# A change to a kernel

A Trainium2 kernel in raw Bass. Each change is traced through the code before it is run; then its result is given, and at the end why.

## The inputs

From the reference program:

~~~python
kernel_name = 'mk_flamingo_gated_d1_seqx_r4_d6f9ee'
~~~

The reference program's inputs, by name, type and shape:

~~~text
x: float32 [16, 100, 512]
ctx_512: float32 [16, 361, 128]
g_xattn: float32 [1]
g_ffn: float32 [1]
L0_xattn_Wq: float32 [512, 512]
L0_xattn_Wkv_expand: float32 [1024, 128]
L0_xattn_Wout: float32 [512, 512]
L0_ffn_router_w: float32 [512, 8]
L0_ffn_gate_w: float32 [8, 512, 1024]
L0_ffn_up_w: float32 [8, 512, 1024]
L0_ffn_down_w: float32 [8, 1024, 512]
~~~

## The kernel

This version passes the check below. Parts that the changes do not touch are left out, as marked.

~~~python
from contextlib import ExitStack
import concourse.bass as bass
from concourse import mybir
F32 = mybir.dt.float32
F32R = mybir.dt.float32r
BF16 = mybir.dt.bfloat16
I32 = mybir.dt.int32
ALU = mybir.AluOpType
ACT = mybir.ActivationFunctionType
AX = mybir.AxisListType
P = 128
BANK = 512
EPS = 1e-5
MASKED = -3.0e38
OUT_OF_BOUNDS = 1 << 20
class Signal:
    def __init__(self, sem, per, credit=0):
        self.sem, self.per, self.credit = sem, per, credit
    def after(self, turn, count):
        return turn * self.per + (self.credit + count)
class Chain:
    def __init__(self, eng, sem):
        self.eng, self.sem, self.count = eng, sem, 0
    def add(self, ins):
        ins.then_inc(self.sem, 1)
        self.count += 1
    def settle(self):
        if self.count:
            self.eng.wait_ge(self.sem, self.count)
    def link(self, ins):
        self.add(ins)
        self.settle()
def flamingo_block(nc, x, ctx, g_xattn, g_ffn, Wq, Wkv, Wout, router_w, gate_w, up_w, down_w, out):
    B, S, H = x.shape
    L = ctx.shape[2]
    E, _, I = gate_w.shape
    HD = 32
    NH = H // HD
    T = B * S
    KC = H // P
    CB = 4
    NCH = B // CB
    CT = CB * S
    HP = P // HD
    NT = CB * KC
    SCALE = HD ** -0.5
    QB = -(-S // HD)
    LEFT = (QB - 1) * HD
    CAP = 224
    TT = 2
    TR = CAP // TT
    BLOCKS = -(-T // CAP)
    SLOTS = BLOCKS * CAP
    MORE = E * (BLOCKS - 1)
    UNITS_MAX = E + (T - E) // CAP
    NJ = 4
    JW = I // NJ
    JC = JW // P
    DEEP = 3
    KEEP = 2 * HP
    XW = H + 8
# ... lines 62 to 66 left out
    x1_rows = nc.dram_tensor("x1_rows", [T, XW], F32, kind="Internal").ap()
    x2_rows = nc.dram_tensor("x2_rows", [T, H], F32, kind="Internal").ap()
    token_table = nc.dram_tensor("token_table", [E * SLOTS, 1], I32, kind="Internal").ap()
    unit_table = nc.dram_tensor("unit_table", [UNITS_MAX, 2], I32, kind="Internal").ap()
    st = ExitStack()
    with st:
        def sb(name, shape, dt):
            return st.enter_context(nc.sbuf_tensor(name, shape, dt))
        def sem(name):
            return st.enter_context(nc.semaphore(name))
# ... lines 77 to 80 left out
        before = sb("before", [P, S], BF16)
# ... lines 82 to 122 left out
            def __init__(self, name):
                self.bn = sb(f"{name}_bn", [P, CB, 6], F32)
                self.half = sb(f"{name}_half", [P, CB], I32)
                self.mean, self.var, self.nhv, self.tmp, self.rstd, self.shift = (
                    sb(f"{name}_{k}", [P, CB], F32) for k in ("mean", "var", "nhv", "tmp", "rstd", "shift"))
# ... lines 128 to 178 left out
        gate_p, up_p = (st.enter_context(nc.psum_tensor(f"{k}_banks", [P, JC, BANK], F32)) for k in ("gate", "up"))
        banks = ([gate_p[:, 0], gate_p[:, 1], up_p[:, 0], up_p[:, 1]] +
                 [st.enter_context(nc.psum_tensor(f"bank{i}", [P, BANK], F32)) for i in range(4, 8)])
        score_b, turn_b, out_b, misc_b = banks[0:4], banks[4:6], banks[6], banks[7]
        class Part:
            def __init__(self, number, first, stop, bank):
# ... lines 185 to 199 left out
        first_token_b, first_context_b = (banks[7], *banks[1:4]), banks[6]
        row_b, first_b, router_mean_b = score_b[0], turn_b, misc_b[:, CT + 2 * CB * E + 2 * E:CT + 2 * CB * E + 3 * E]
        early = xn
        in_unit = pT[:].rearrange("p a j s -> p (a j s)")[:, 0:CB * CAP].rearrange("p (i t q) -> p i t q", i=CB, t=TT)
# ... lines 204 to 288 left out
        CONSTS = 24
# ... lines 290 to 304 left out
            def load_chunk(c):
                sp.wait_ge(xn_done.sem, xn_done.after(c, 0))
                for rows in (slice(0, 96), slice(96, S)):
                    sp.dma_start(xt[rows], x_chunk[c][rows]).then_inc(xt_loaded.sem, 16)
            def load_context(c):
                sp.wait_ge(cT_ready.sem, cT_ready.after(c, 0))
                sp.dma_start(ctx_t[0:S], ctx_chunk[bass.ds(c, 1)].rearrange("c s i d -> (c s) i d")).then_inc(ctx_loaded.sem, 16)
            def load_residual(c, i):
                sp.wait_ge(x1_done.sem, x1_done.after(c, i - 1))
                sp.dma_start(xr[0:S, i % 2, :], xf[bass.ds(c * CT + i * S, S), :]).then_inc(xr_loaded[i % 2].sem, 16)
            def store_x1(c):
                sp.wait_ge(x1_done.sem, x1_done.after(c, CB))
                sp.dma_start(x1_rows[bass.ds(c * CT, CT), 0:H].rearrange("(i s) d -> s i d", s=S), x1[0:S, :, 0:H]
                             ).then_inc(x1_stored.sem, 16)
            def store_x2(c):
                sp.wait_ge(x2_done.sem, x2_done.after(c, CB))
                sp.dma_start(x2_rows[bass.ds(c * CT, CT), :].rearrange("(i s) d -> s i d", s=S), x2[0:S]).then_inc(x2_stored.sem, 16)
# ... lines 322 to 340 left out
            def load_weights(e, u, j, w):
                s = j % 2
                part = slice(j * JW, (j + 1) * JW)
                src = (gate_w[bass.ds(e, 1), :, part], up_w[bass.ds(e, 1), :, part], down_w[bass.ds(e, 1), part, :])[w]
                sp.wait_ge(w_lo[w].sem, w_lo[w].after(u, j - 1))
                sp.dma_start(raw[:, s, w, :].rearrange("p (k n) -> p k n", k=KC if w < 2 else JC),
                             src.rearrange("e (k p) n -> p (e k) n", p=P)).then_inc(raw_loaded[w][s].sem, 16)
            def load_step(e, u, j):
                for w in range(3):
                    load_weights(e, u, j, w)
# ... lines 351 to 422 left out
            def root(ln, b=slice(0, CB)):
                return nc.gpsimd.tensor_tensor(ln.rstd[0:S, b], ln.var[0:S, b], minus_half[0:S, b], ALU.pow)
            def root_first(h):
                pool.wait_ge(ln1_ready.sem, h + 1)
                root(norm1, slice(2 * h, 2 * h + 2)).then_inc(root1_done.sem, 1)
            def normalise(dst, src, ln, i):
                return nc.gpsimd.tensor_scalar(dst[0:S, i, :], src[0:S, i, 0:H], ln.mean[0:S, i:i + 1],
                                               ln.rstd[0:S, i:i + 1], ALU.add, ALU.mult)
            def root_tokens(c):
                pool.wait_ge(ln1_ready.sem, ln1_ready.after(c, 1))
                root(norm1).then_inc(root1_done.sem, 1)
            def normalise_tokens(c, i):
                if c == 0 and i % 2 == 0:
                    pool.wait_ge(root1_done.sem, i // 2 + 1)
                if c and i == 0:
                    pool.wait_ge(root1_done.sem, root1_done.after(c, 1))
                if c:
                    pool.wait_ge(xT_ready.sem, xT_ready.after(c - 1, i + 1))
                normalise(xn, xt, norm1, i).then_inc(xn_done.sem, 1)
            def scale_probs(c, n):
                pool.wait_ge(inv_done.sem, inv_done.after(c, n + 1))
                pool.wait_ge(pT_ready.sem, pT_ready.after(c, n + 1 - DEEP))
                nc.gpsimd.tensor_tensor(pn[0:S, (c * NT + n) % DEEP], pr[0:S, n % 2], inv[0:S, n % HP].unsqueeze(2).to_broadcast([S, HP, S]),
                                        ALU.mult).then_inc(probs.sem, 1)
            def root_chunk(c):
                pool.wait_ge(ln2_ready.sem, ln2_ready.after(c, 1))
                root(norm2).then_inc(root2_done.sem, 1)
            def normalise_rows(c, i):
                if i == 0:
                    pool.wait_ge(root2_done.sem, root2_done.after(c, 1))
                    pool.wait_ge(x2_stored.sem, x2_stored.after(c, 0))
                normalise(x2, x1, norm2, i).then_inc(x2_done.sem, 1)
            def root_rows(part):
                b = part.batches
                pool.wait_ge(last_var_ready, part.number + 1)
                nc.gpsimd.tensor_tensor(norm2.rstd[0:S, b], norm2.var[0:S, b], minus_half[0:S, b], ALU.pow).then_inc(last_root_done, 1)
            def clear_early(c):
                pool.wait_ge(xT_ready.sem, xT_ready.after(c, CB))
                nc.gpsimd.memset(early[0:TR, 0:TT, :], 0.0).then_inc(early_cleared, 1)
            def gather_early(c):
                pool.wait_ge(early_cleared, 1)
                pool.wait_ge(x2_stored.sem, x2_stored.after(c, 0))
                pool.wait_ge(early_loaded, 16)
                pool.sem_inc(wait_passed, 1)
                for t in range(TT):
                    nc.gpsimd.indirect_dma_start(early[0:TR, t, :], None, x2_rows[0:T - CT, :],
                                                 bass.IndirectOffsetOnAxis(ap=idx_now[0:TR, t:t + 1], axis=0),
                                                 bounds_check=T - CT - 1, oob_is_err=False).then_inc(early_gathered, 16)
            def scatter_row(part, i):
                nc.gpsimd.indirect_dma_start(token_table, bass.IndirectOffsetOnAxis(ap=part.slot_i[0:S, i:i + 1], axis=0),
                                             part.tok_i[0:S, i:i + 1], None).then_inc(tok_scattered.sem, 16)
            def scatter_tokens(c, part):
                if c == 0:
                    pool.wait_ge(tok_scattered.sem, tok_scattered.after(0, 0))
                pool.wait_ge(slots_done.sem, slots_done.after(c, part.number + 1))
                pool.sem_inc(wait_passed, 1)
                for i in range(part.first, part.stop):
                    scatter_row(part, i)
            def scatter_token(c, part, i):
                if i == 0:
                    pool.wait_ge(slots_done.sem, slots_done.after(c, part.number + 1))
                    pool.sem_inc(wait_passed, 1)
                scatter_row(part, i)
            def store_scale(c, part):
                nc.gpsimd.dma_start(x1_rows[bass.ds(c * CT, CT), H:XW].rearrange("(i s) d -> s i d", s=S), part.scale[0:S]
                                    ).then_inc(tok_scattered.sem, 16)
# ... lines 489 to 603 left out
            def gather_tokens(u):
                for t in range(TT):
                    nc.gpsimd.indirect_dma_start(xg[0:TR, t, :], None, x2_rows,
                                                 bass.IndirectOffsetOnAxis(ap=idx_next[0:TR, t:t + 1], axis=0),
                                                 bounds_check=T - 1, oob_is_err=False).then_inc(xg_loaded.sem, 16)
            def load_next(base, u):
                pool.wait_ge(g_lo_done.sem, g_lo_done.after(u, 0))
                nc.gpsimd.dma_start(idx_next[0:TR], token_table[bass.ds(base, CAP), :].rearrange("(p t) o -> p (t o)", p=TR)
                                    ).then_inc(idx_next_loaded.sem, 16)
            def take_next(u):
                pool.wait_ge(idx_next_loaded.sem, idx_next_loaded.after(u - 1, 16))
                pool.sem_inc(wait_passed, 1)
                gather_tokens(u)
            def gather_next(base, u):
                load_next(base, u)
                take_next(u)
            def gather_now(base, u):
                nc.gpsimd.dma_start(idx_now[0:TR], token_table[bass.ds(base, CAP), :].rearrange("(p t) o -> p (t o)", p=TR)
                                    ).then_inc(idx_now_loaded.sem, 16)
                pool.wait_ge(idx_now_loaded.sem, idx_now_loaded.after(u, 16))
                pool.sem_inc(wait_passed, 1)
                for t in range(TT):
                    nc.gpsimd.indirect_dma_start(x1g[0:TR, t, :], None, x1_rows,
                                                 bass.IndirectOffsetOnAxis(ap=idx_now[0:TR, t:t + 1], axis=0),
                                                 bounds_check=T - 1, oob_is_err=False).then_inc(x1g_loaded.sem, 16)
            def send_rows(u):
                for t in range(TT):
                    pool.wait_ge(rows_done.sem, rows_done.after(u, t + 1))
                    pool.sem_inc(wait_passed, 1)
                    nc.gpsimd.indirect_dma_start(of, bass.IndirectOffsetOnAxis(ap=idx_now[0:TR, t:t + 1], axis=0),
                                                 rows[0:TR, t, :], None, bounds_check=T - 1,
                                                 oob_is_err=False).then_inc(rows_sent.sem, 16)
            def wait_sent(u):
                pool.wait_ge(rows_sent.sem, rows_sent.after(u, 16 * TT))
                pool.sem_inc(unit_sent.sem, 1)
            def first_slot(u):
                return pool.value_load(units[0:1, bass.ds(u * 2 + 1, 1)], min_val=0, max_val=slot_max)
# ... lines 641 to 671 left out
        def _(act):
            def copy(dst, src):
                return nc.scalar.activation(dst, src, ACT.Copy)
            for s in (exp_done, silu_done, h_hi_done):
                act.sem_inc(s.sem, s.credit)
            def split_weights(n):
                act.wait_ge(w_turned, n + 1)
                dst = wq_hi[:, n, :] if n < KC else wkv_hi[:, (n - 4) * 512:(n - 3) * 512] if n < 6 else wo_hi[:, n - 6, :]
                copy(dst, weight_b[n][:]).then_inc(w_hi_done, 1)
            def split_token(c, i, bank=misc_b):
                act.wait_ge(xT_ready.sem, xT_ready.after(c, i + 1))
                copy(tokens_hi[c % 2][:, :, i * S:(i + 1) * S],
                     bank[:, 0:KC * S].rearrange("p (k s) -> p k s", k=KC)).then_inc(x_hi_done.sem, 1)
            def split_context(c, bank=misc_b):
                act.wait_ge(cT_ready.sem, cT_ready.after(c, 1))
                copy(context_hi[c % 2], bank[:, 0:CT]).then_inc(c_hi_done.sem, 1)
            def keep_keys(c, m):
                act.wait_ge(k_ready.sem, k_ready.after(c, m + 1))
                copy(keys[c % 2][:, m, :], (misc_b if c else score_b[m % 2 * 2])[:, 0:CT]).then_inc(k_done.sem, 1)
            def keep_queries(c, m):
                act.wait_ge(q_ready.sem, q_ready.after(c, m + 1))
                nc.scalar.activation(queries[c % 2][:, m, :], (misc_b if c else score_b[m % 2 * 2 + 1])[:, 0:CT], ACT.Copy,
                                     scale=SCALE).then_inc(q_done.sem, 1)
            def keep_values(c, i):
                act.wait_ge(v_ready.sem, v_ready.after(c, i + 1))
                copy(v[0:S, i].rearrange("p h d -> p (h d)"), (out_b if i else turn_b[0])[0:S, :]).then_inc(v_done.sem, 1)
            def split_output(c, i):
                act.wait_ge(o_ready.sem, o_ready.after(c, i + 1))
                act.wait_ge(y_ready.sem, y_ready.after(c, i))
                copy(ao_hi[:], out_b[:, 0:KC * S].rearrange("p (k s) -> p k s", k=KC)).then_inc(ao_hi_done.sem, 1)
            def keep_normed(c, i, bank=misc_b):
                act.wait_ge(x2T_ready.sem, x2T_ready.after(c, i + 1))
                copy(x2T[:, :, i * S:(i + 1) * S],
                     bank[:, 0:KC * S].rearrange("p (k s) -> p k s", k=KC)).then_inc(x2T_copied.sem, 1)
            def exp_logits(c):
                act.wait_ge(logits_ready.sem, logits_ready.after(c, 1))
                nc.scalar.activation(ex_t[:], whole.logits, ACT.Exp, scale=-1.0).then_inc(ex_t_done.sem, 1)
            def exponentials(c, n):
                act.wait_ge(max_done.sem, max_done.after(c, n + 1))
                act.wait_ge(probs.sem, probs.after(c, n - 2 + 1))
                for h in range(KC):
                    ins = nc.scalar.activation(pr[0:S, n % 2, h, :], score_b[n % HP][0:S, h * S:(h + 1) * S], ACT.Exp,
                                               bias=nmx[0:S, n % HP, h:h + 1],
                                               accum_out=tot[0:S, n % HP, h:h + 1])
                ins.then_inc(exp_done.sem, 1)
            def norm_rows(c, part):
                act.wait_ge(ln2_ready.sem, ln2_ready.after(c, part.number + 1))
                act.wait_ge(x2_stored.sem, x2_stored.after(c, 0))
                for i in range(part.first, part.stop):
                    nc.scalar.activation(x2[0:S, i, :], x1[0:S, i, 0:H], ACT.Identity, bias=norm2.shift[0:S, i:i + 1],
                                         scale=norm2.rstd[0:S, i:i + 1]).then_inc(x2_done.sem, 1)
            def exp_rows(c, part):
                act.wait_ge(last_root_done, part.number + 1)
                act.wait_ge(logits_ready.sem, logits_ready.after(c, part.stop))
                for i in range(part.first, part.stop):
                    ins = nc.scalar.activation(ex[0:S, i], part.ex_b[i], ACT.Exp, scale=norm2.rstd[0:S, i:i + 1])
                ins.then_inc(ex_done.sem, 1)
            def split_first(h):
                act.wait_ge(gT_ready.sem, gT_ready.after(0, h + 1))
                copy(x_hi[:, 2 * h:2 * h + 2, 0:CAP], first_b[h][:, 0:2 * CAP].rearrange("p (k s) -> p k s", k=2)
                     ).then_inc(g_hi_done.sem, 1)
# ... lines 733 to 749 left out
            split_token(0, 3, first_token_b[3])
            split_context(0, first_context_b)
            split_weights(4)
            split_weights(5)
# ... lines 754 to 776 left out
            exponentials(0, 3)
            split_context(1)
            keep_values(0, 1)
            keep_keys(1, 0)
# ... lines 781 to 811 left out
            exponentials(1, 3)
            split_context(2)
            keep_values(1, 0)
            split_output(0, 3)
# ... lines 816 to 854 left out
            exponentials(2, 3)
            split_context(3)
            split_output(1, 3)
            keep_keys(3, 0)
# ... lines 859 to 932 left out
            def split_tokens(u):
                for t in range(TT):
                    act.wait_ge(gT_ready.sem, gT_ready.after(u, t + 1))
                    copy(x_hi[:, :, t * TR:(t + 1) * TR], xT_b[t][:, 0:KC * TR].rearrange("p (k s) -> p k s", k=KC)
                         ).then_inc(g_hi_done.sem, 1)
# ... lines 938 to 975 left out
        def _(dve):
            chain = Chain(dve, dve_chain)
            link = chain.link
            def lo_part(dst, src, hi):
                return nc.vector.tensor_tensor(dst, src, hi.bitcast(F32), ALU.subtract)
# ... lines 981 to 1000 left out
            def split_weights(n):
                dve.wait_ge(w_hi_done, n + 1)
                hi, lo = ((wq_hi[:, n, :], wq_lo[:, n, :]) if n < KC else
                          (wkv_hi[:, (n - 4) * 512:(n - 3) * 512], wkv_lo[:, (n - 4) * 512:(n - 3) * 512]) if n < 6 else
                          (wo_hi[:, n - 6, :], wo_lo[:, n - 6, :]))
                lo_part(lo, weight_b[n][:], hi).then_inc(w_lo_done, 1)
            def stats(c, i):
                if c:
                    dve.wait_ge(xt_loaded.sem, xt_loaded.after(c, 32))
                    dve.wait_ge(xn_done.sem, xn_done.after(c, 0))
                else:
                    dve.wait_ge(first_loaded[i // 2], 32)
                chain.add(nc.vector.bn_stats(norm1.bn[0:S, i, :], xt[0:S, i, :]))
            def split_token(c, i, bank=misc_b):
                dve.wait_ge(x_hi_done.sem, x_hi_done.after(c, i + 1))
                r = slice(i * S, (i + 1) * S)
                lo_part(tokens_lo[c % 2][:, :, r], bank[:, 0:KC * S].rearrange("p (k s) -> p k s", k=KC),
                        tokens_hi[c % 2][:, :, r]).then_inc(x_lo_done.sem, 1)
            def split_context(c, bank=misc_b):
                dve.wait_ge(c_hi_done.sem, c_hi_done.after(c, 1))
                lo_part(context_lo[c % 2], bank[:, 0:CT], context_hi[c % 2]).then_inc(c_lo_done.sem, 1)
# ... lines 1022 to 1033 left out
            def rows_stats(c, i):
                dve.wait_ge(x1_done.sem, x1_done.after(c, i + 1))
                chain.add(nc.vector.bn_stats(norm2.bn[0:S, i, :], x1[0:S, i, 0:H]))
            def low_output(c, i):
                dve.wait_ge(ao_hi_done.sem, ao_hi_done.after(c, i + 1))
                lo_part(ao_lo[:], out_b[:, 0:KC * S].rearrange("p (k s) -> p k s", k=KC), ao_hi[:]).then_inc(ao_lo_done.sem, 1)
            def split(u, j, w):
                s = j % 2
                dve.wait_ge(w_hi[w].sem, w_hi[w].after(u, j + 1))
                hi, lo = (gu_hi[:, s, w], gu_lo[:, s, w]) if w < 2 else (dn_hi[:, s], dn_lo[:, s])
                lo_part(lo, raw[:, s, w, :].rearrange("p (k n) -> p k n", k=KC if w < 2 else JC), hi).then_inc(w_lo[w].sem, 1)
# ... lines 1045 to 1075 left out
            CHOOSE_STEPS = 10
# ... lines 1077 to 1093 left out
            PLACE_STEPS = 6
            def settled(step, c, part, k):
                chain.settle()
                step(c, part, k)
            def first_rows_var(c):
                chain.settle()
                for part in range(4):
                    norm_step(norm2, part, last_parts[0].batches)
                chain.settle()
                dve.sem_inc(last_var_ready, 1)
            def first_rows_shift(c):
                dve.wait_ge(last_root_done, 1)
                norm_step(norm2, 5, last_parts[0].batches)
                chain.settle()
                dve.sem_inc(ln2_ready.sem, 1)
            def centre_router():
                dve.wait_ge(small_loaded, 48)
                dve.wait_ge(mean_ready, 1)
                nc.vector.tensor_tensor(router_c[:], router_mean_b.unsqueeze(1).to_broadcast([P, KC, E]), router[:], ALU.subtract
                                        ).then_inc(router_centred, 1)
            def choose_rows(c, part):
                if part.number == 0:
                    chain.add(nc.vector.tensor_copy(toks[1][0:S], tok_f[0:S]))
                for k in range(7):
                    settled(choose, c, part, k)
                if part.number:
                    chain.add(nc.vector.tensor_tensor(late_first[0:S], cand[0:S, CB - 1, 0:1], best[0:S, CB - 1:CB], ALU.is_equal))
                choose(c, part, 7)
            def place_rows(c, part, begin, end):
                for k in range(begin, end):
                    settled(place, c, part, k)
            def in_first_unit(c):
                chain.settle()
                dve.wait_ge(o_ready.sem, o_ready.after(c, CB))
                for i in range(CB - 1):
                    nc.vector.tensor_scalar(in_unit[0:S, i].rearrange("p t q -> p (t q)"),
                                            slot_of[0:S].rearrange("p t q -> p (t q)"), slot_f[0:S, i:i + 1], None,
                                            ALU.is_equal).then_inc(in_unit_done, 1)
# ... lines 1132 to 1138 left out
                link(nc.vector.tensor_tensor(tmp, even_mean, odd_mean, ALU.subtract))
                chain.add(nc.vector.tensor_scalar(var, var, 1.0 / H, EPS, ALU.mult, ALU.add))
                link(nc.vector.scalar_tensor_tensor(out=tmp, in0=tmp, scalar=0.25, in1=tmp, op0=ALU.mult, op1=ALU.mult))
                link(nc.vector.tensor_tensor(var, var, tmp, ALU.add))
                dve.sem_inc(last_var_ready, 1)
            def late_shift(c):
                i = CB - 1
                mean, rstd, shift = (t[0:S, i:i + 1] for t in (norm2.mean, norm2.rstd, norm2.shift))
                dve.wait_ge(last_root_done, 2)
                link(nc.vector.scalar_tensor_tensor(out=shift, in0=mean, scalar=-0.5, in1=rstd, op0=ALU.mult, op1=ALU.mult))
                dve.sem_inc(ln2_ready.sem, 1)
            def late_in_first_unit(c):
                part = last_parts[1]
                dve.wait_ge(rank_ready.sem, rank_ready.after(c, 2))
                link(nc.vector.tensor_tensor(late_slot[0:S], part.rank[:, 0, 0:1], next_slot[0:S, 0:1], ALU.add))
                nc.vector.tensor_scalar(in_unit[0:S, CB - 1].rearrange("p t q -> p (t q)"), slot_of[0:S].rearrange("p t q -> p (t q)"),
                                        late_slot[0:S, 0:1], late_first[0:S, 0:1], ALU.is_equal, ALU.mult).then_inc(in_unit_done, 1)
            def unit_names():
                dve.wait_ge(consts, CONSTS)
                chain.settle()
                link(nc.vector.tensor_tensor(picked[0:MORE], thr[0:MORE], ident[0:MORE, 0:MORE], ALU.mult))
                link(nc.vector.tensor_reduce(u_rank[0:MORE], picked[0:MORE], AX.X, ALU.add))
                link(nc.vector.tensor_copy(unit_row[0:MORE, 1:2], u_rank[0:MORE]))
                link(nc.vector.tensor_tensor(valid[0:MORE], ident[0:MORE, 0:MORE].rearrange("p (e k) -> p e k", e=E),
                                             rev_e[0:MORE].unsqueeze(2).to_broadcast([MORE, E, BLOCKS - 1]), ALU.mult))
                link(nc.vector.tensor_reduce(u_valid[0:MORE], valid[0:MORE].rearrange("p e k -> p (e k)"), AX.X, ALU.add))
                link(nc.vector.tensor_scalar(unit_row[0:MORE, 0:1], u_valid[0:MORE], -1.0, float(E), ALU.mult, ALU.add))
            def unit_counts():
                chain.settle()
                link(nc.vector.tensor_tensor(valid[0:MORE], next_slot[0:MORE].unsqueeze(2).to_broadcast([MORE, E, BLOCKS - 1]),
                                             thr[0:MORE].rearrange("p (e k) -> p e k", e=E), ALU.is_gt))
                vflat = valid[0:MORE].rearrange("p e k -> p (e k)")
                link(nc.vector.tensor_reduce(u_count[0:MORE], vflat, AX.X, ALU.add))
                link(nc.vector.tensor_copy(more_units[0:MORE], u_count[0:MORE]))
                link(nc.vector.tensor_tensor(picked[0:MORE], vflat, earlier[0:MORE], ALU.mult))
                link(nc.vector.tensor_reduce(u_rank[0:MORE], picked[0:MORE], AX.X, ALU.add))
                link(nc.vector.tensor_tensor(picked[0:MORE], vflat, ident[0:MORE, 0:MORE], ALU.mult))
                link(nc.vector.tensor_reduce(u_valid[0:MORE], picked[0:MORE], AX.X, ALU.add))
                link(nc.vector.tensor_scalar(u_valid[0:MORE], u_valid[0:MORE], -float(OUT_OF_BOUNDS), float(E + OUT_OF_BOUNDS),
                                             ALU.mult, ALU.add))
                link(nc.vector.tensor_tensor(u_rank[0:MORE], u_rank[0:MORE], u_valid[0:MORE], ALU.add))
                nc.vector.tensor_copy(u_slot[0:MORE], u_rank[0:MORE]).then_inc(rows_known, 1)
            def split_first(h):
                dve.wait_ge(g_hi_done.sem, g_hi_done.after(0, h + 1))
                lo_part(x_lo[:, 2 * h:2 * h + 2, 0:CAP], first_b[h][:, 0:2 * CAP].rearrange("p (k s) -> p k s", k=2),
                        x_hi[:, 2 * h:2 * h + 2, 0:CAP]).then_inc(g_lo_done.sem, 1)
            def row_max(c, n):
                if n % HP == 0:
                    dve.wait_ge(s_ready.sem, s_ready.after(c, n // HP + 1))
                nc.vector.tensor_reduce(nmx[0:S, n % HP], score_b[n % HP][0:S, 0:KC * S].rearrange("p (h s) -> p h s", h=KC),
                                        AX.X, ALU.max, negate=True).then_inc(max_done.sem, 1)
            def inverse(c, n):
                dve.wait_ge(exp_done.sem, exp_done.after(c, n + 1))
                dve.wait_ge(probs.sem, probs.after(c, n + 1 - HP))
                nc.vector.reciprocal(inv[0:S, n % HP], tot[0:S, n % HP]).then_inc(inv_done.sem, 1)
            def keep_turned(c, n):
                dve.wait_ge(pT_ready.sem, pT_ready.after(c, n + 1))
                dve.wait_ge(o_ready.sem, o_ready.after(c, n // HP - 1))
                nc.vector.tensor_copy(pT[0:S, n % KEEP], turn_b[n % 2][0:S, 0:KC * S].rearrange("p (h s) -> p h s", h=KC)
                                      ).then_inc(pT_copied.sem, 1)
            def first_norm(h, part):
                if part < 5:
                    norm_step(norm1, part, slice(2 * h, 2 * h + 2))
                else:
                    chain.settle()
                    dve.sem_inc(ln1_ready.sem, 1)
            def tokens_norm(c, part):
                if part < 5:
                    norm_step(norm1, part)
                else:
                    chain.settle()
                    dve.sem_inc(ln1_ready.sem, 1)
            def rows_norm(c, part):
                if part < 5:
                    norm_step(norm2, part)
                else:
                    chain.settle()
                    dve.sem_inc(ln2_ready.sem, 1)
            stats(0, 0)
            stats(0, 1)
            first_norm(0, 0)
            stats(0, 2)
            stats(0, 3)
            first_norm(0, 1)
            first_norm(0, 2)
            first_norm(0, 3)
            first_norm(0, 4)
            first_norm(0, 5)
            first_norm(1, 0)
            first_norm(1, 1)
            first_norm(1, 2)
            first_norm(1, 3)
            first_norm(1, 4)
            first_norm(1, 5)
            split_weights(0)
            split_weights(1)
            split_weights(2)
            split_weights(3)
            split_token(0, 0, first_token_b[0])
            split_token(0, 1, first_token_b[1])
            split_token(0, 2, first_token_b[2])
            split_token(0, 3, first_token_b[3])
            split_context(0, first_context_b)
            split_weights(4)
            split_weights(5)
            split_weights(6)
            stats(1, 0)
            stats(1, 1)
            stats(1, 2)
            stats(1, 3)
            tokens_norm(1, 0)
            tokens_norm(1, 1)
            tokens_norm(1, 2)
            tokens_norm(1, 3)
            tokens_norm(1, 4)
            tokens_norm(1, 5)
            split_weights(7)
            split_weights(8)
            split_weights(9)
            split_token(1, 0)
            split_token(1, 1)
            split_token(1, 2)
            row_max(0, 0)
            row_max(0, 1)
            row_max(0, 2)
            stats(2, 0)
            inverse(0, 0)
            row_max(0, 3)
            stats(2, 1)
            stats(2, 2)
            inverse(0, 1)
            split_token(1, 3)
            stats(2, 3)
            inverse(0, 2)
            tokens_norm(2, 0)
            tokens_norm(2, 1)
            keep_turned(0, 0)
            inverse(0, 3)
            split_context(1)
            tokens_norm(2, 2)
            tokens_norm(2, 3)
            tokens_norm(2, 4)
            tokens_norm(2, 5)
            row_max(0, 4)
            row_max(0, 5)
            row_max(0, 6)
            row_max(0, 7)
            inverse(0, 4)
            keep_turned(0, 1)
            keep_turned(0, 2)
            inverse(0, 5)
            keep_turned(0, 3)
            keep_turned(0, 4)
            keep_turned(0, 5)
            split_token(2, 0)
            inverse(0, 6)
            low_output(0, 0)
            inverse(0, 7)
            row_max(0, 8)
            row_max(0, 9)
            row_max(0, 10)
            row_max(0, 11)
            inverse(0, 8)
            inverse(0, 9)
            keep_turned(0, 6)
            keep_turned(0, 7)
            inverse(0, 10)
            residual(0, 0)
            split_token(2, 1)
            row_max(0, 12)
            rows_stats(0, 0)
            row_max(0, 13)
            row_max(0, 14)
            inverse(0, 11)
            inverse(0, 12)
            low_output(0, 1)
            keep_turned(0, 8)
            stats(3, 0)
            stats(3, 1)
            stats(3, 2)
            stats(3, 3)
            split_token(2, 2)
            split_token(2, 3)
            keep_turned(0, 9)
            keep_turned(0, 10)
            row_max(0, 15)
            inverse(0, 13)
            keep_turned(0, 11)
            residual(0, 1)
            rows_stats(0, 1)
            keep_turned(0, 12)
            tokens_norm(3, 0)
            tokens_norm(3, 1)
            tokens_norm(3, 2)
            inverse(0, 14)
            inverse(0, 15)
            row_max(1, 0)
            row_max(1, 1)
            keep_turned(0, 13)
            low_output(0, 2)
            row_max(1, 2)
            tokens_norm(3, 3)
            inverse(1, 0)
            keep_turned(0, 14)
            keep_turned(0, 15)
            inverse(1, 1)
            tokens_norm(3, 4)
            row_max(1, 3)
            residual(0, 2)
            rows_stats(0, 2)
            inverse(1, 2)
            inverse(1, 3)
            tokens_norm(3, 5)
            split_context(2)
            low_output(0, 3)
            row_max(1, 4)
            row_max(1, 5)
            row_max(1, 6)
            keep_turned(1, 0)
            row_max(1, 7)
            inverse(1, 4)
            inverse(1, 5)
            keep_turned(1, 1)
            keep_turned(1, 2)
            residual(0, 3)
            inverse(1, 6)
            rows_stats(0, 3)
            rows_norm(0, 0)
            rows_norm(0, 1)
            inverse(1, 7)
            rows_norm(0, 2)
            rows_norm(0, 3)
            rows_norm(0, 4)
            rows_norm(0, 5)
            keep_turned(1, 3)
            split_token(3, 0)
            row_max(1, 8)
            row_max(1, 9)
            row_max(1, 10)
            row_max(1, 11)
            low_output(1, 0)
            keep_turned(1, 4)
            inverse(1, 8)
            inverse(1, 9)
            keep_turned(1, 5)
            split_token(3, 1)
            inverse(1, 10)
            inverse(1, 11)
            residual(1, 0)
            keep_turned(1, 6)
            keep_turned(1, 7)
            row_max(1, 12)
            row_max(1, 13)
            row_max(1, 14)
            row_max(1, 15)
            keep_turned(1, 8)
            low_output(1, 1)
            keep_turned(1, 9)
            keep_turned(1, 10)
            inverse(1, 12)
            split_token(3, 2)
            residual(1, 1)
            keep_turned(1, 11)
            inverse(1, 13)
            rows_stats(1, 0)
            rows_stats(1, 1)
            keep_turned(1, 12)
            low_output(1, 2)
            inverse(1, 14)
            inverse(1, 15)
            split_token(3, 3)
            keep_turned(1, 13)
            row_max(2, 0)
            row_max(2, 1)
            row_max(2, 2)
            settled(choose, 0, whole, 0)
            keep_turned(1, 14)
            inverse(2, 0)
            row_max(2, 3)
            keep_turned(1, 15)
            settled(choose, 0, whole, 1)
            settled(choose, 0, whole, 2)
            settled(choose, 0, whole, 3)
            inverse(2, 1)
            settled(choose, 0, whole, 4)
            settled(choose, 0, whole, 5)
            settled(choose, 0, whole, 6)
            residual(1, 2)
            keep_turned(2, 0)
            keep_turned(2, 1)
            rows_stats(1, 2)
            split_context(3)
            low_output(1, 3)
            row_max(2, 4)
            settled(choose, 0, whole, 7)
            inverse(2, 2)
            inverse(2, 3)
            row_max(2, 5)
            row_max(2, 6)
            row_max(2, 7)
            settled(choose, 0, whole, 8)
            settled(choose, 0, whole, 9)
            settled(place, 0, whole, 0)
            settled(place, 0, whole, 1)
            settled(place, 0, whole, 2)
            settled(place, 0, whole, 3)
            settled(place, 0, whole, 4)
# ... lines 1446 to 1616 left out
            def split_tokens(u):
                for t in range(TT):
                    dve.wait_ge(g_hi_done.sem, g_hi_done.after(u, t + 1))
                    lo_part(x_lo[:, :, t * TR:(t + 1) * TR], xT_b[t][:, 0:KC * TR].rearrange("p (k s) -> p k s", k=KC),
                            x_hi[:, :, t * TR:(t + 1) * TR]).then_inc(g_lo_done.sem, 1)
# ... lines 1622 to 1650 left out
            def finish(u, t):
                if t == 0:
                    dve.wait_ge(x1g_loaded.sem, x1g_loaded.after(u, 16 * TT))
                    dve.wait_ge(unit_sent.sem, unit_sent.after(u, 0))
                    dve.wait_ge(y_done.sem, y_done.after(u, 1))
                else:
                    dve.wait_ge(dn_done.sem, dn_done.after(u, NJ))
                nc.vector.scalar_tensor_tensor(out=rows[0:TR, t, :], in0=y_b[t][0:TR, :], scalar=x1g[0:TR, t, H:H + 1],
                                               in1=x1g[0:TR, t, 0:H], op0=ALU.mult, op1=ALU.add).then_inc(rows_done.sem, 1)
# ... lines 1660 to 1674 left out
        def _(pe):
            def three(dst, a, b, first, last):
                nc.tensor.matmul(dst, a[0], b[0], start=first, stop=False)
                nc.tensor.matmul(dst, a[0], b[1], start=False, stop=False)
                return nc.tensor.matmul(dst, a[1], b[0], start=False, stop=last)
            for s in (cT_ready, pT_ready, o_ready, y_ready, gu_ready, dn_done):
                pe.sem_inc(s.sem, s.credit)
            pe.wait_ge(consts, 12)
            def warm(n, bank=misc_b):
                for _ in range(n):
                    nc.tensor.transpose(bank[:, 0:P], ident[:], ident[:])
# ... lines 1686 to 1698 left out
            def turn_chunk(c, i, bank=misc_b, first=False):
                pe.wait_ge(xn_done.sem, xn_done.after(c, i + 1))
                if first:
                    if i:
                        pe.wait_ge(w_lo_done, i + 1)
                for k in range(KC):
                    ins = nc.tensor.transpose(bank[:, k * S:(k + 1) * S], xn[0:S, i, k * P:(k + 1) * P], ident[0:S, 0:S])
                ins.then_inc(xT_ready.sem, 1)
            def turn_context(c, bank=misc_b):
                pe.wait_ge(ctx_loaded.sem, ctx_loaded.after(c, 16))
                for i in range(CB):
                    ins = nc.tensor.transpose(bank[:, i * S:(i + 1) * S], ctx_t[0:S, i, :], ident[0:S, 0:S])
                ins.then_inc(cT_ready.sem, 1)
# ... lines 1712 to 1732 left out
            def values(c, i):
                if i == 0:
                    pe.wait_ge(pT_copied.sem, pT_copied.after(c, -1))
                else:
                    pe.wait_ge(x1_done.sem, x1_done.after(c, i - 1))
                r = slice(i * S, (i + 1) * S)
                three((out_b if i else turn_b[0])[0:S, :], (context_hi[c % 2][:, r], context_lo[c % 2][:, r]), (wkv_hi[:, H:2 * H], wkv_lo[:, H:2 * H]),
                      True, True).then_inc(v_ready.sem, 1)
            def mask_scores(c, i):
# ... lines 1742 to 1755 left out
            def scores(c, i):
                t = slice(i * S, (i + 1) * S)
                for m in range(KC):
                    for r in range(HP):
                        p = slice(r * HD, (r + 1) * HD)
                        ins = nc.tensor.matmul(score_b[r][0:S, m * S:(m + 1) * S], queries[c % 2][p, m, t], keys[c % 2][p, m, t], start=False,
                                               stop=m == KC - 1, tile_position=(r * HD, 0), skip_group_check=True)
                ins.then_inc(s_ready.sem, 1)
            def turn_probs(c, n):
# ... lines 1765 to 1771 left out
                for h in range(HP):
                    ins = nc.tensor.transpose(turn_b[n % 2][0:S, h * S:(h + 1) * S], pn[0:S, (c * NT + n) % DEEP, h, :], ident[0:S, 0:S])
                ins.then_inc(pT_ready.sem, 1)
            def weigh(c, i):
# ... lines 1776 to 1784 left out
            def project_part(c, i, k):
                if k == 0:
                    pe.wait_ge(ao_lo_done.sem, ao_lo_done.after(c, i + 1))
                ins = three(out_b[0:S, :], (ao_hi[:, k, :], ao_lo[:, k, :]), (wo_hi[:, k, :], wo_lo[:, k, :]),
                            k == 0, k == KC - 1)
                if k == KC - 1:
                    ins.then_inc(y_ready.sem, 1)
            def turn_normed(c, i, bank=misc_b):
                pe.wait_ge(x2_done.sem, x2_done.after(c, i + 1))
                for k in range(KC):
                    ins = nc.tensor.transpose(bank[:, k * S:(k + 1) * S], x2[0:S, i, k * P:(k + 1) * P], ident[0:S, 0:S])
                ins.then_inc(x2T_ready.sem, 1)
            def route(c):
                pe.wait_ge(x2T_copied.sem, x2T_copied.after(c, CB))
                if c == 0:
                    pe.wait_ge(router_widened, 1)
                for k in range(KC):
                    for i in range(CB):
                        ins = nc.tensor.matmul(whole.logits[i * HD:(i + 1) * HD, :], router_wide[:, k, :],
                                               x2T[:, k, i * S:(i + 1) * S], start=k == 0, stop=k == KC - 1,
                                               tile_position=(0, i * HD), skip_group_check=True)
                ins.then_inc(logits_ready.sem, 1)
            def turn_logits(c):
                pe.wait_ge(ex_t_done.sem, ex_t_done.after(c, 1))
                pe.sem_inc(pe_wait_passed, 1)
                nc.tensor.transpose(whole.turned, ex_t[:], ident[:]).then_inc(ex_ready.sem, 1)
            def rank(c, part):
                pe.wait_ge(hot_done.sem, hot_done.after(c, part.number + 1))
                nc.tensor.matmul(part.rank_from[part.first], before[0:S, :], hot[0:S, part.batches].rearrange("p i e -> p (i e)"),
                                 start=True, stop=False, skip_group_check=True)
                for i in range(part.first, part.stop - 1):
                    nc.tensor.matmul(part.rank_from[i + 1], ones[0:S, :],
                                     hot[0:S, i:i + 1, :].to_broadcast([S, part.stop - 1 - i, E]), start=False, stop=False,
                                     skip_group_check=True)
                for i in range(part.first, part.stop):
                    ins = nc.tensor.matmul(part.total, ones[0:S, :], hot[0:S, i, :], start=False,
                                           stop=i == part.stop - 1, skip_group_check=True)
                ins.then_inc(rank_ready.sem, 1)
            def router_mean(c):
                pe.wait_ge(small_loaded, 48)
                for k in range(KC):
                    ins = nc.tensor.matmul(router_mean_b, mean_of[:], router[:, k, :], start=k == 0, stop=k == KC - 1,
                                           skip_group_check=True)
                ins.then_inc(mean_ready, 1)
            def turn_row(c, i):
                pe.wait_ge(x1_done.sem, x1_done.after(c, i + 1))
                if i:
                    pe.wait_ge(x2T_copied.sem, x2T_copied.after(c, i))
                else:
                    pe.wait_ge(exp_done.sem, exp_done.after(c, NT - HP + 1))
                for k in range(KC):
                    ins = nc.tensor.transpose(row_b[:, k * S:(k + 1) * S], x1[0:S, i, k * P:(k + 1) * P], ident[0:S, 0:S])
                ins.then_inc(x2T_ready.sem, 1)
            def route_row(c, i):
                pe.wait_ge(x2T_copied.sem, x2T_copied.after(c, i + 1))
                part = last_parts[0] if i < last_parts[0].stop else last_parts[1]
                if i == 0:
                    pe.wait_ge(router_centred, 1)
                    pe.wait_ge(exp_done.sem, exp_done.after(c, NT - HP + 2))
                elif i == CB - 1:
                    pe.wait_ge(exp_done.sem, exp_done.after(c, NT))
                for k in range(KC):
                    ins = nc.tensor.matmul(part.ex_b[i], x2T[:, k, i * S:(i + 1) * S], router_c[:, k, :],
                                           start=k == 0, stop=k == KC - 1, skip_group_check=True)
                ins.then_inc(logits_ready.sem, 1)
            def turn_early(c, t):
                if t == 0:
                    pe.wait_ge(early_gathered, 16 * TT)
                for k in range(KC):
                    col = k % 2 * CAP + t * TR
                    ins = nc.tensor.matmul(first_b[k // 2][:, col:col + TR], early[0:TR, t, k * P:(k + 1) * P], ident[0:TR, 0:TR],
                                           start=False, stop=t == TT - 1, is_transpose=True, skip_group_check=True)
                    if t == TT - 1 and k % 2 == 1:
                        ins.then_inc(gT_ready.sem, 1)
            def keep_warm(n):
                for _ in range(n):
                    nc.tensor.matmul(misc_b[:, 0:H], wo_hi[:, 0, 0:P], wo_hi[:, 1, :], start=True, stop=True, skip_group_check=True)
            def gather_late(c, i):
                pe.wait_ge(in_unit_done, i + 1)
                pe.wait_ge(x2_done.sem, x2_done.after(c, i + 1))
                if i == 0:
                    pe.wait_ge(pT_copied.sem, pT_copied.after(c, NT))
                for k in range(KC):
                    col = k % 2 * CAP
                    nc.tensor.matmul(first_b[k // 2][:, col:col + CAP], x2[0:S, i, k * P:(k + 1) * P],
                                     in_unit[0:S, i].rearrange("p t q -> p (t q)"), start=i == 0 and k % 2 == 0,
                                     stop=False, skip_group_check=True)
            warm(36)
            turn_weights(0)
            turn_weights(1)
            turn_weights(2)
            turn_weights(3)
            turn_context(0, first_context_b)
            turn_chunk(0, 0, first_token_b[0], True)
            turn_chunk(0, 1, first_token_b[1], True)
            turn_chunk(0, 2, first_token_b[2], True)
            turn_chunk(0, 3, first_token_b[3], True)
            turn_weights(4)
            turn_weights(5)
            query_part(0, 0, 0)
            query_part(0, 0, 1)
            query_part(0, 0, 2)
            query_part(0, 0, 3)
            key_tile(0, 0)
            turn_weights(6)
            query_part(0, 1, 0)
            turn_weights(7)
            turn_weights(8)
            turn_weights(9)
            key_tile(0, 1)
            key_tile(0, 2)
            query_part(0, 1, 1)
            query_part(0, 1, 2)
            query_part(0, 1, 3)
            query_part(0, 2, 0)
            key_tile(0, 3)
            query_part(0, 2, 1)
            query_part(0, 2, 2)
            pe.wait_ge(w_lo_done, 7)
            values(0, 0)
            pe.wait_ge(w_lo_done, 10)
            turn_chunk(1, 0)
            query_part(0, 2, 3)
            query_part(0, 3, 0)
            query_part(0, 3, 1)
            pe.wait_ge(x_lo_done.sem, x_lo_done.after(1, 1))
            turn_chunk(1, 1)
            query_part(0, 3, 2)
            query_part(0, 3, 3)
            pe.wait_ge(x_lo_done.sem, x_lo_done.after(1, 2))
            turn_chunk(1, 2)
            mask_scores(0, 0)
            scores(0, 0)
            pe.wait_ge(x_lo_done.sem, x_lo_done.after(1, 3))
            turn_chunk(1, 3)
            pe.wait_ge(w_lo_done, 10)
            warm(36, turn_b[1])
            pe.wait_ge(x_lo_done.sem, x_lo_done.after(1, 4))
            turn_context(1)
            values(0, 1)
            warm(6, turn_b[1])
            turn_probs(0, 0)
            mask_scores(0, 1)
            scores(0, 1)
            pe.wait_ge(c_lo_done.sem, c_lo_done.after(1, 1))
            key_tile(1, 0)
            turn_probs(0, 1)
            turn_probs(0, 2)
            pe.wait_ge(k_done.sem, k_done.after(1, 1))
            query_part(1, 0, 0)
            query_part(1, 0, 1)
            query_part(1, 0, 2)
            query_part(1, 0, 3)
            turn_probs(0, 3)
            turn_probs(0, 4)
            turn_probs(0, 5)
            weigh(0, 0)
            pe.wait_ge(q_done.sem, q_done.after(1, 1))
            turn_chunk(2, 0)
            mask_scores(0, 2)
            scores(0, 2)
            pe.wait_ge(x_lo_done.sem, x_lo_done.after(2, 1))
            key_tile(1, 1)
            project_part(0, 0, 0)
            project_part(0, 0, 1)
            turn_probs(0, 6)
            turn_probs(0, 7)
            pe.wait_ge(k_done.sem, k_done.after(1, 2))
            query_part(1, 1, 0)
            query_part(1, 1, 1)
            project_part(0, 0, 2)
            project_part(0, 0, 3)
            query_part(1, 1, 2)
            query_part(1, 1, 3)
            values(0, 2)
            pe.wait_ge(q_done.sem, q_done.after(1, 2))
            turn_chunk(2, 1)
            mask_scores(0, 3)
            scores(0, 3)
            pe.wait_ge(x_lo_done.sem, x_lo_done.after(2, 2))
            key_tile(1, 2)
            weigh(0, 1)
            turn_probs(0, 8)
            pe.wait_ge(k_done.sem, k_done.after(1, 3))
            query_part(1, 2, 0)
            query_part(1, 2, 1)
            query_part(1, 2, 2)
            query_part(1, 2, 3)
            turn_probs(0, 9)
            turn_probs(0, 10)
            pe.wait_ge(q_done.sem, q_done.after(1, 3))
            turn_chunk(2, 2)
            project_part(0, 1, 0)
            project_part(0, 1, 1)
            pe.wait_ge(x_lo_done.sem, x_lo_done.after(2, 3))
            turn_chunk(2, 3)
            project_part(0, 1, 2)
            project_part(0, 1, 3)
            pe.wait_ge(x_lo_done.sem, x_lo_done.after(2, 4))
            key_tile(1, 3)
            turn_probs(0, 11)
            turn_probs(0, 12)
            pe.wait_ge(k_done.sem, k_done.after(1, 4))
            query_part(1, 3, 0)
            query_part(1, 3, 1)
            query_part(1, 3, 2)
            query_part(1, 3, 3)
            values(0, 3)
            mask_scores(1, 0)
            scores(1, 0)
            weigh(0, 2)
            turn_probs(0, 13)
            turn_probs(0, 14)
            pe.wait_ge(q_done.sem, q_done.after(1, 4))
            turn_context(2)
            turn_probs(0, 15)
            project_part(0, 2, 0)
            project_part(0, 2, 1)
            project_part(0, 2, 2)
            project_part(0, 2, 3)
            values(1, 0)
            weigh(0, 3)
            mask_scores(1, 1)
            scores(1, 1)
            pe.wait_ge(c_lo_done.sem, c_lo_done.after(2, 1))
            key_tile(2, 0)
            turn_probs(1, 0)
            turn_probs(1, 1)
            project_part(0, 3, 0)
            project_part(0, 3, 1)
            project_part(0, 3, 2)
            project_part(0, 3, 3)
            turn_probs(1, 2)
            pe.wait_ge(k_done.sem, k_done.after(2, 1))
            query_part(2, 0, 0)
            turn_probs(1, 3)
            query_part(2, 0, 1)
            query_part(2, 0, 2)
            query_part(2, 0, 3)
            values(1, 1)
            pe.wait_ge(q_done.sem, q_done.after(2, 1))
            turn_chunk(3, 0)
            mask_scores(1, 2)
            scores(1, 2)
            pe.wait_ge(x_lo_done.sem, x_lo_done.after(3, 1))
            key_tile(2, 1)
            weigh(1, 0)
            turn_probs(1, 4)
            pe.wait_ge(k_done.sem, k_done.after(2, 2))
            query_part(2, 1, 0)
            query_part(2, 1, 1)
            query_part(2, 1, 2)
            turn_probs(1, 5)
            query_part(2, 1, 3)
            turn_probs(1, 6)
            project_part(1, 0, 0)
            pe.wait_ge(q_done.sem, q_done.after(2, 2))
            turn_chunk(3, 1)
            project_part(1, 0, 1)
            project_part(1, 0, 2)
            project_part(1, 0, 3)
            pe.wait_ge(x_lo_done.sem, x_lo_done.after(3, 2))
# ... lines 2047 to 2281 left out
            def turn_tokens(u):
                pe.wait_ge(xg_loaded.sem, xg_loaded.after(u, 16 * TT))
                pe.wait_ge(g_lo_done.sem, g_lo_done.after(u, 0))
                for t in range(TT):
                    for k in range(KC):
                        ins = nc.tensor.transpose(xT_b[t][:, k * TR:(k + 1) * TR], xg[0:TR, t, k * P:(k + 1) * P], ident[0:TR, 0:TR])
                    ins.then_inc(gT_ready.sem, 1)
# ... lines 2289 to 2346 left out
_INS = ["x", "ctx_512", "g_xattn", "g_ffn", "L0_xattn_Wq", "L0_xattn_Wkv_expand", "L0_xattn_Wout", "L0_ffn_router_w",
        "L0_ffn_gate_w", "L0_ffn_up_w", "L0_ffn_down_w"]
def kernel(**inputs):
# ... lines 2350 to 2354 left out
    for name in _INS:
        a = np.ascontiguousarray(inputs[name])
        arrays[f"in_{name}"] = a
        args.append(nc.dram_tensor(f"in_{name}", a.shape, mybir.dt.from_np(a.dtype), kind="ExternalInput").ap())
    out = nc.dram_tensor("out_x", inputs["x"].shape, F32, kind="ExternalOutput").ap()
# ... lines 2360 to 2363 left out
~~~

## The check

Each version is built for the chip and then run in the instruction-level simulator with its race detector on. The run must end, and the outputs must be finite and agree with the reference within bounds. A version can fail by a data race, a semaphore race, a deadlock, NaN or inf, wrong values, a read of memory that it has not written, or a refusal by the build. The simulator fills memory that was never written with NaN and refuses most reads of bytes that still belong to an earlier tile. The race detector takes semaphore waits and drains, with what follows from them, as order. Queue order serves between TensorE's matmuls and transposes, except in the row-tile case below; on another engine it does not order a compute instruction's write after an earlier compute instruction's read, whatever the distance. It also counts as data races, when nothing orders them, two engines on one PSUM bank and 32-partition quadrant, reads included; two matmuls from different row tiles of one tiling mode into one bank and quadrant; and two Pool instructions in which different Q7 cores both read or both write the same 16 partitions, the cores being counted from each operand's start partition. A wait on an engine's compute instruction covers its earlier compute instructions. Most reads of SBUF or PSUM bytes last written under another tensor's name are refused, padding included.

## Change 1, to the kernel above

~~~diff
--- before.py
+++ after.py
@@ -1261,20 +1261,20 @@
             row_max(0, 0)
             row_max(0, 1)
             row_max(0, 2)
+            split_token(1, 3)
             stats(2, 0)
             inverse(0, 0)
             row_max(0, 3)
+            split_context(1)
             stats(2, 1)
             stats(2, 2)
             inverse(0, 1)
-            split_token(1, 3)
             stats(2, 3)
             inverse(0, 2)
             tokens_norm(2, 0)
             tokens_norm(2, 1)
             keep_turned(0, 0)
             inverse(0, 3)
-            split_context(1)
             tokens_norm(2, 2)
             tokens_norm(2, 3)
             tokens_norm(2, 4)
@@ -1315,9 +1315,9 @@
             keep_turned(0, 8)
             stats(3, 0)
             stats(3, 1)
+            split_token(2, 2)
             stats(3, 2)
             stats(3, 3)
-            split_token(2, 2)
             split_token(2, 3)
             keep_turned(0, 9)
             keep_turned(0, 10)
@@ -1918,7 +1918,7 @@
             pe.wait_ge(x_lo_done.sem, x_lo_done.after(1, 3))
             turn_chunk(1, 3)
             pe.wait_ge(w_lo_done, 10)
-            warm(36, turn_b[1])
+            warm(18, turn_b[1])
             pe.wait_ge(x_lo_done.sem, x_lo_done.after(1, 4))
             turn_context(1)
             values(0, 1)
~~~

### Trace

1. The hunks, in order.
   - DVE, around `row_max(0, 2)`: `split_token(1, 3)` moves from after `inverse(0, 1)` to before `stats(2, 0)`. It waits on x_hi_done, reads misc_b and tokens_hi[1], writes tokens_lo[1], and increments x_lo_done.
   - Same hunk: `split_context(1)` moves from after `inverse(0, 3)` to between `row_max(0, 3)` and `stats(2, 1)`. It waits on c_hi_done, reads misc_b and context_hi[1], writes context_lo[1], and increments c_lo_done.
   - DVE: `split_token(2, 2)` moves ahead of `stats(3, 2)` and `stats(3, 3)`, with the same buffers at chunk parity 0.
   - PE: `warm(36, turn_b[1])` becomes `warm(18, turn_b[1])`, 18 fewer transposes into bank 5.

2. New DVE order of the first region: row_max(0,0), (0,1), (0,2); split_token(1,3); stats(2,0); inverse(0,0); row_max(0,3); split_context(1); stats(2,1); stats(2,2); inverse(0,1); stats(2,3); inverse(0,2); and so on. A DVE wait blocks everything behind it, since the Trainium skill gives VectorE a strict FIFO. The question for each moved split is what its wait needs, and whether that needs something now behind it.

3. `split_token(1, 3)` waits `x_hi_done.after(1, 4)`, which ACT's split_token(1,3) gives after `xT_ready.after(1, 4)`. PE's `turn_chunk(1, 3)` supplies that, behind `x_lo_done.after(1, 3)`, which DVE's split_token(1,2) has already met. The PE side is free. On ACT the call lies in the omitted lines 754 to 776. If it stands after exponentials(0,2), the loop through inverse(0,0) would already close here. That order is not printed, so nothing is decided from this move.

4. `split_context(1)` waits `c_hi_done.after(1, 1)`. Chunk 1's increment is ACT's `split_context(1)`: `copy(context_hi[c % 2], bank[:, 0:CT]).then_inc(c_hi_done.sem, 1)`. The ACT program prints `exponentials(0, 3)` on the line directly before `split_context(1)`. ScalarE is strict FIFO too, so the copy cannot issue until exponentials(0,3) has passed its waits.

5. What does exponentials(0,3) need? With n = 3:
   - `act.wait_ge(max_done.sem, max_done.after(c, n + 1))` wants 4 row maxima. row_max(0,3) stands before DVE's split_context(1), so this one can be met.
   - `act.wait_ge(probs.sem, probs.after(c, n - 2 + 1))` wants count 2 past the credit. Only `scale_probs` is shown incrementing probs, once per call, so scale_probs(0,0) and scale_probs(0,1) must both complete. The reason is visible: pr has two slots (`n % 2`), and slot 1 still holds the exponentials of n = 1.

6. scale_probs(0,1) on Pool opens with `pool.wait_ge(inv_done.sem, inv_done.after(c, n + 1))`, which is count 2 for n = 1. The increments come from DVE's `nc.vector.reciprocal(...).then_inc(inv_done.sem, 1)`. inverse(0,0) stands before split_context(1) and gives the first. The second is inverse(0,1), which now stands after split_context(1).

7. The loop by value:
   - DVE sits at c_hi_done for chunk 1, with inv_done at 1 past its credit.
   - Pool sits in scale_probs(0,1), wanting 2.
   - ACT sits in exponentials(0,3), with probs at 1 past its credit and wanting 2.
   - ACT's split_context(1) is behind that, so c_hi_done never rises.

   Could a credit open it? `after` returns `turn * self.per + (self.credit + count)`, so any credit is added on the waiting side as well. In the old order inverse(0,1) ran before split_context(1), and this ring did not exist.

8. Are there other ways to raise c_hi_done to that level? The other ACT split_context calls printed are chunk 0, earlier, and chunks 2 and 3, later on the same queue. The wait for turn 1 is above what chunk 0 gives. The ring stays closed.

9. `split_token(2, 2)`: the skipped stats(3,2) and stats(3,3) feed tokens_norm(3,0), which is far behind. The stats(3,0) call still in front already waits on `xt_loaded` and `xn_done` for chunk 3. ACT's split of (2,2) hangs on turn_chunk(2,2), not on those statistics. No chain count is taken between them, because split_token uses no Chain, and tokens_norm still follows all four stats.

10. `warm(18, turn_b[1])`: these results have no shown reader, no semaphore is attached, and the `w_lo_done` wait in front stays. Later writers of bank 5 are TensorE transposes in queue order. The shorter burst changes timing only.

11. PSUM for the earlier splits: `pe.wait_ge(x_lo_done.sem, x_lo_done.after(1, 4))` still guards turn_context(1), and `c_lo_done.after(2 - 1, 1)` still guards key_tile(1,0). No new overlap on misc_b arises from the moves themselves.

12. Weighing: the ring DVE split_context(1) → ACT exponentials(0,3) → Pool scale_probs(0,1) → DVE inverse(0,1) is closed on every schedule by printed lines. A similar ring from split_token(1,3) is possible, but its ACT position is omitted, and it would end the same way. The forecast is that the engines stall in chunk 0, batch 0, and the run never ends.

Verdict before the run: it deadlocks (chance of passing: 3 in 100).

### Result

The version deadlocked.

~~~text
DeadlockException: Deadlock detected!
simulate(): machine quiescent with 17 timeline(s) still parked — deadlock:
  Core 0: PL waits for DVE, DVE waits for ACT, ACT waits for PL.
  The program has branches, so an instruction said to be still to come may never run.
  Core 0: PL is stuck at I-322 (EventSemaphore, just before kernel.py:445): inv_done (Sem134) is 1 and must be >= 2. DVE I-1887 (Reciprocal, kernel.py:1193) would add 1, but comes 6 instructions after I-1878, where DVE is stuck; 62 more instructions would add to it.
  Core 0: DVE
~~~

## Trying a fix

Step 7 found this ring. The message agrees: PL's `inv_done` (Sem134) is 1, needs 2, and DVE's I-1887, the `Reciprocal` of `inverse(0, 1)`, lies 6 instructions beyond I-1878, likely the wait of `split_context(1)`. The DVE line is cut. That split must follow `inverse(0, 1)`.

~~~diff
--- before.py
+++ after.py
@@ -1266,8 +1266,8 @@
             inverse(0, 0)
             row_max(0, 3)
-            split_context(1)
             stats(2, 1)
             stats(2, 2)
             inverse(0, 1)
+            split_context(1)
             stats(2, 3)
             inverse(0, 2)
~~~

With `inverse(0, 1)` in front, `inv_done` reaches 2, `scale_probs(0, 1)` frees `exponentials(0, 3)`, and the context copy follows. `turn_context(1)` needs no later DVE step. `c_lo_done` now no longer covers `keep_turned(0, 0)` or `inverse(0, 3)`, so the left-out waits of `turn_probs` must do so themselves. The other moved splits show no ring, and no count changes, so passing is likely. Chance of passing: 86 in 100.

The patched version passed the check.

The run confirms that `split_context(1)` can wait once `inverse(0, 1)` has issued; no chip ran the patched version. The fault is cured with no order added. Given up is the hoist over `stats(2, 1)`, `stats(2, 2)` and `inverse(0, 1)`; six calls are still overtaken. The forecast's remark about the waits of `turn_probs` guesses at left-out lines. The other hunks passed together with the patch. The fix's "must follow" holds for the ACT order as printed: `split_context(1)` ahead of `exponentials(0, 3)` on ACT would also take this ring apart, but that was not run.

## Why change 1 failed

The rule comes from the code and the Trainium skill's strict FIFO for ScalarE and VectorE: a wait must not stand ahead of the instruction on its own queue that it depends on through other engines. Before the change, `split_context(1)` stood after `inverse(0, 3)`, so `inverse(0, 1)` had already issued.

A chip would hang too, since its queues are in order and the semaphore values are the same; not run there.

The trace in hindsight. The trace's forecast was right, by the real cause. Steps 4 to 8 decided it.

Step 10 is false in "Later writers of bank 5 are TensorE transposes": `gather_late` also writes `first_b[1]`, which is `turn_b[1]`, with plain matmuls. Queue order on TensorE still covers them.

Step 11 misquotes "`c_lo_done.after(2 - 1, 1)`"; the line reads `c_lo_done.after(1, 1)`, which has the same value, so the guard it names is there.

Step 3's doubt about `split_token(1, 3)` rested on left-out ACT calls. The first increment of `inv_done` shows that `inverse(0, 0)`, behind that split, ran, and the patched version keeps the split early. The ring that step 12 calls possible is therefore absent. The patched version also keeps the early `split_token(2, 2)` and `warm(18, turn_b[1])`.

To carry over. When a wait moves earlier on an in-order engine queue, follow it through the other engines' printed order and see whether it needs an increment from an instruction it has just overtaken.
